# A change to a kernel

A Trainium2 kernel in raw Bass. Each change is traced through the code before it is run; then its result is given, and at the end why.

## The inputs

From the reference program:

~~~python
kernel_name = 'mk_audio_tower_d1_tok_audfeat1024_r4_b59509'
~~~

The reference program's inputs, by name, type and shape:

~~~text
x: float32 [64, 1, 750]
L0_tok_w1: float32 [32, 1, 15]
L0_tok_b1: float32 [32]
L0_tok_w2: float32 [64, 32, 7]
L0_tok_b2: float32 [64]
L0_tok_w3: float32 [256, 64, 9]
L0_tok_b3: float32 [256]
L0_tok_w4: float32 [256, 8, 3]
L0_tok_b4: float32 [256]
L0_tok_w5: float32 [256, 256, 1]
L0_tok_b5: float32 [256]
L0_tok_rope_freqs: float32 [8]
L0_tok_norm_w: float32 [256]
L0_attn_w_qkv: float32 [256, 3072]
L0_attn_w_out: float32 [1024, 256]
L0_attn_b_out: float32 [256]
L0_attn_ln_gamma: float32 [256]
L0_attn_ln_beta: float32 [256]
L0_ffn_Wg: float32 [256, 8]
L0_ffn_W1: float32 [8, 256, 512]
L0_ffn_W2: float32 [8, 512, 256]
~~~

## The kernel

This version passes the check below. Parts that the changes do not touch are left out, as marked.

~~~python
from contextlib import ExitStack
import concourse.bass as bass
from concourse import mybir
F32 = mybir.dt.float32
F32R = mybir.dt.float32r
BF16 = mybir.dt.bfloat16
ALU = mybir.AluOpType
ACT = mybir.ActivationFunctionType
AX = mybir.AxisListType
P = 128
CLIPS = 64
FRAMES = 5
DIM = 256
KC = DIM // P
HEADS, HEAD_DIM = 32, 32
INNER = HEADS * HEAD_DIM
HC = INNER // P
EXPERTS, HIDDEN = 8, 512
HK = HIDDEN // P
Q4 = 4
GROUP_CLIPS = 6
GT = GROUP_CLIPS * FRAMES
GROUPS = -(-CLIPS // GROUP_CLIPS)
STACKS = -(-GROUPS // Q4)
SLOTS = STACKS * P
TOK = GROUPS * GT
FULL_GROUPS = CLIPS // GROUP_CLIPS
REST_CLIPS = CLIPS - FULL_GROUPS * GROUP_CLIPS
C1, K1, S1, PAD1 = 32, 15, 8, 7
PER = 4
WINDOW = S1 * (PER - 1) + K1
L1 = 94
BLOCKS = 24
# ... lines 34 to 36 left out
PAIRS = (K3 + 1) // 2
H2_COLS = (PAD3 + L2) // 2 + 1
PARITIES = 2
BANK = 512
C1_STEP = BANK // CLIPS
C_PARTS = BLOCKS // C1_STEP
PAIR_COUNT = HC // 2
UNITS = STACKS * PAIR_COUNT
DEPTH = 3
SCOLS = 2 * GT
PROJ_BANK = 4
SHARED_PV = 3
OUT_BANK = (7, 3, 0)
TURN_BANK = (7, 7, 7)
UP_BANK = (1, 2, 3, 0)
ACC_BANK = (4, 5)
SHARE_BANK = (6, 7)
FINAL_BANK = (1, 2, 3)
REAL = CLIPS * FRAMES
TILE = GT * Q4
AHEAD = 2
LAG = 2
WARM = (5, 3, 20, 4, 3, 5)
RAW_SLOTS, SPLIT_SLOTS = 4, 3
ECOLS = KC * HIDDEN + HK * DIM
PIECES = 4
PIECE = ECOLS // PIECES
SCALE = float(HEAD_DIM) ** -0.5
PI = 3.14159265358979
TWO_PI_HI, TWO_PI_MID, TWO_PI_LO = 6.28125, 1.9353071693331003e-03, 1.025271e-11
ROUNDER = 12582912.0
LN_EPS, RMS_EPS, ATT_EPS, TOP_EPS = 1e-5, 1e-8, 1e-6, 1e-8
COL_B1, COL_B2, COL_B3, COL_B4, COL_FRAME, COL_FREQ, COL_PHASE, COL_SIGN, SMALL = 0, 1, 2, 4, 6, 7, 39, 71, 103
ROW_NORM, ROW_BOUT, ROW_GAMMA, ROW_BETA, ROW_B5, ROWS = range(6)
def unit_of(u):
    s, p = divmod(u, PAIR_COUNT)
    return s, p, min(Q4, GROUPS - Q4 * s)
def pv_bank(u):
    return 0 if u < SHARED_PV or u == UNITS - 2 else PROJ_BANK
def build(nc, xw, small, w2, w3, w45, rows, consts, w_qkv, w_out, W1, W2, out):
    with ExitStack() as ctx:
        def sb(name, shape, dt=F32, life=ctx):
            return life.enter_context(nc.sbuf_tensor(name, shape, dt))
        def sem(name):
            return ctx.enter_context(nc.semaphore(name))
        with ExitStack() as conv:
# ... lines 83 to 89 left out
            h4 = sb("h4", [P, KC, SLOTS], life=conv)
        raw = sb("raw", [P, RAW_SLOTS, ECOLS])
        w4_s = w45_s[:, 0:KC * 3 * P].rearrange("p (m j o) -> p m j o", m=KC, j=3)
        w5_s = w45_s[:, KC * 3 * P:].rearrange("p (k o) -> p k o", k=KC)
# ... lines 94 to 100 left out
        with ExitStack() as early:
            qkv_hi = sb("qkv_hi", [P, KC, 3 * INNER], F32R, life=early)
            qkv_lo = sb("qkv_lo", [P, KC, 3 * INNER], F32R, life=early)
        exp_hi = sb("exp_hi", [P, SPLIT_SLOTS, ECOLS], F32R)
        exp_lo = sb("exp_lo", [P, SPLIT_SLOTS, ECOLS], F32R)
        with ExitStack() as early:
            qT = sb("qT", [P, HC, TOK], life=early)
# ... lines 108 to 163 left out
        ps = ctx.enter_context(nc.psum_tensor("ps", [P, 8, BANK], F32))
# ... lines 165 to 167 left out
        ld_qkv = [sem(f"ld_qkv{i}") for i in range(6)]
        ld_raw = [sem(f"ld_raw{i}") for i in range(RAW_SLOTS)]
        pad_zero, end_zero = sem("pad_zero"), sem("end_zero")
        const_ready, prob_zero = sem("const_ready"), sem("prob_zero")
        conv1_mm, conv1_act = sem("conv1_mm"), sem("conv1_act")
        conv2_mm, conv2_act = sem("conv2_mm"), sem("conv2_act")
        conv3_mm, conv3_act = sem("conv3_mm"), sem("conv3_act")
        conv4_mm, conv4_act = sem("conv4_mm"), sem("conv4_act")
        conv5_mm, conv5_act = sem("conv5_mm"), sem("conv5_act")
        angle, sines, table_ready = sem("angle"), sem("sines"), sem("table_ready")
        gate_split, zeros_ready = sem("gate_split"), sem("zeros_ready")
        rope_part, rope_y = sem("rope_part"), sem("rope_y")
        squares, rstd_var = sem("squares"), sem("rstd_var")
        root = [sem(f"root{i}") for i in range(4)]
        stat_ready = [None] + [sem(f"stat_ready{i}") for i in range(1, 4)]
        mv_ready = [None] + [sem(f"mv_ready{i}") for i in range(1, 4)]
        h_ready = sem("h_ready")
        xn_ready, xT_mm, xT_high, xT_low = sem("xn_ready"), sem("xT_mm"), sem("xT_high"), sem("xT_low")
        raw_low_pool = sem("raw_low_pool")
        qkv_high, qkv_low, qkv_low_pool = sem("qkv_high"), sem("qkv_low"), sem("qkv_low_pool")
        proj_mm, proj_out = sem("proj_mm"), sem("proj_out")
        score_mm, s_max, s_shift, s_exp = sem("score_mm"), sem("s_max"), sem("s_shift"), sem("s_exp")
        s_sum, s_inv, s_norm, s_turn = sem("s_sum"), sem("s_inv"), sem("s_norm"), sem("s_turn")
        pv_mm, att_high, att_low, att_zero = sem("pv_mm"), sem("att_high"), sem("att_low"), sem("att_zero")
        out_mm, out_read, hb_ready = sem("out_mm"), sem("out_read"), sem("hb_ready")
        raw_high, raw_low = sem("raw_high"), sem("raw_low")
        gate_mm, g_step, g_exp, comb_ready = sem("gate_mm"), sem("g_step"), sem("g_exp"), sem("comb_ready")
        up_mm, relu_done, sq_done = sem("up_mm"), sem("relu_done"), sem("sq_done")
        hid_high, hid_low = sem("hid_high"), sem("hid_low")
        relu_out, down_mm = sem("relu_out"), sem("down_mm")
        sel_ready, root_ready, root_split = sem("sel_ready"), sem("root_ready"), sem("root_split")
        root_turned, spread_ready = sem("root_turned"), sem("spread_ready")
        spread_mm, share_out = sem("spread_mm"), sem("share_out")
        acc_out, final_mm, final_dve, final_act = sem("acc_out"), sem("final_mm"), sem("final_dve"), sem("final_act")
        stored, stored_act = sem("stored"), sem("stored_act")
        def v(s, *halves):
            return ("project", [("v", s, half) for half in halves])
        def qk(p, first=0, end=4):
            return ("project", [(kind, hc) for hc in (2 * p, 2 * p + 1) for kind in "qk"][first:end])
        plan = [v(0, 0), ("turn 1", 1), v(0, 1), ("turn 1", 2), qk(0), qk(1, 0, 1),
                ("scores", 0), qk(1, 1, 4), qk(2, 0, 1),
                ("scores", 1), qk(2, 1, 4), qk(3, 0, 1),
                ("scores", 2), qk(3, 1, 2), ("pv", 0), qk(3, 2, 4),
                ("scores", 3), v(1, 0), ("pv", 1), v(1, 1),
                ("scores", 4), v(2, 0), ("pv", 2), v(2, 1),
                ("scores", 5), ("pv", 3),
                ("scores", 6), ("pv", 4),
# ... lines 215 to 217 left out
                ("scores", 10), ("pv", 8),
                ("scores", 11), ("pv", 9), ("finish", 11), ("out", 0), ("pv", 10), ("pv", 11), ("residual", 0),
                ("normalize", 0), ("out", 1), ("turn 2", 0), ("residual", 1), ("normalize", 1), ("out", 2),
                ("turn 2", 1)]
        items = [it for what, some in plan if what == "project" for it in some]
        item_at = {it: i for i, it in enumerate(items)}
        def done_before(kind, step):
            return sum(what == kind for what, _ in plan[:plan.index(step)])
        piece_order = [4, 5, 0, 2, 1, 3]
        DVE_LOW = 4
        def piece_of(it):
            if it[0] == "v":
                return 4 + it[2]
            return (0 if it[0] == "q" else 2) + it[1] // 4
        split_after = {u: [] for u in range(UNITS)}
        for n in range(PIECES * (1 + SPLIT_SLOTS)):
            split_after[n if n < PIECES else PIECES + 1 + (n - PIECES) // 2].append(divmod(n, PIECES))
        late_first = [(SPLIT_SLOTS + 1, 0), (SPLIT_SLOTS + 1, 1)]
        late_after = {e: [] for e in range(EXPERTS)}
        for e in range(1, EXPERTS - 1):
            if e + 3 < EXPERTS:
                late_after[e] += [(e + 4, 0), (e + 4, 1)]
            if e + 1 >= SPLIT_SLOTS:
                late_after[e] += [(e + 2, 2), (e + 2, 3)]
        split_order = [it for some in (*split_after.values(), late_first, *late_after.values()) for it in some]
        def for_pool(j, piece):
            return j > SPLIT_SLOTS or (1 <= j and piece % 2 == 1)
        high_at = {it: i + 1 for i, it in enumerate(split_order)}
        low_at = {it: sum(for_pool(*o) == for_pool(*it) for o in split_order[:i + 1])
                  for i, it in enumerate(split_order)}
        def down_done(e):
            return KC * (e + 1)
        def steps_of(u):
            at = plan.index(("scores", u))
            end = plan.index(("scores", u + 1)) if u + 1 < UNITS else len(plan)
            return plan[at + 1:end]
        def moving(x, kc, first=0, end=GROUPS):
            return x[:, kc, :].rearrange("p (g t) -> p g t", t=32)[:, first:end, 0:GT]
        def compact(x, s):
            groups = min(Q4, GROUPS - Q4 * s)
            return x[:, :, GT * Q4 * s:GT * (Q4 * s + groups)].rearrange("p k (g t) -> p k g t", t=GT)
        def turned_ps(n, s, bank):
            src = ps[:, bank, 0:KC * P].rearrange("p (k i) -> p k i", k=KC)
            if n == 0:
                return src
            return src.rearrange("p k (g t) -> p k g t", t=32)[:, :, 0:min(Q4, GROUPS - Q4 * s), 0:GT]
        def turned_to(x, n, s):
            return x[:, :, P * s:P * (s + 1)] if n == 0 else compact(x, s)
        def up_at(n):
            return ps[:, UP_BANK[n % HK], 0:REAL]
        def share_ps(e):
            return ps[:, SHARE_BANK[e % 2], 0:REAL]
        def square_at(n):
            return up_at(n) if n >= AHEAD * HK else relu[:, n, :]
        def parts_ready(pe, e, part):
            for piece in (2 * part, 2 * part + 1):
                pe.wait_ge(raw_high, high_at[e + 1, piece])
                pe.wait_ge(raw_low_pool if for_pool(e + 1, piece) else raw_low, low_at[e + 1, piece])
        def pads(x):
            g = x.rearrange("p n (g t) -> p n g t", t=32)
            return g[:, :, 0:GROUPS, GT:], g[:, :, GROUPS, :]
        def product(pe, dst, pairs, start=True):
            for i, ((w_hi, w_lo), (x_hi, x_lo)) in enumerate(pairs):
                pe.matmul(dst, w_hi, x_hi, start=(start and i == 0), stop=False)
                pe.matmul(dst, w_hi, x_lo, start=False, stop=False)
                last = pe.matmul(dst, w_lo, x_hi, start=False, stop=(i == len(pairs) - 1))
            return last
        def att_copy(dst, u):
            s, p, quads = unit_of(u)
            base = pv_bank(u)
            d = dst[:, 2 * p:2 * p + 2, P * s:P * (s + 1)].rearrange("p c (q i) -> p q c i", q=Q4)
            a = ps[:, base:base + Q4, 0:SCOLS].rearrange("p q (c t) -> p q c t", t=GT)
            return d[:, 0:quads, :, 0:GT], a[:, 0:quads]
        out_rows = out.rearrange("b t d -> (b t) d")
        block = ctx.enter_context(nc.Block())
        @block.sync
        def _(sp):
            for c in range(C_PARTS):
                a = slice(P + BANK * c if c else 0, P + BANK * (c + 1))
                sp.dma_start(xw_s[:, a], xw[:, a]).then_inc(ld_x[c], 16)
                if c == 0:
                    sp.dma_start(small_s[:], small).then_inc(ld_small, 16)
            sp.dma_start(w2_s[:], w2).then_inc(ld_w2, 16)
            sp.dma_start(w3_s[:], w3).then_inc(ld_w3, 16)
            qkv_v = w_qkv.rearrange("(k p) n -> p k n", p=P)
            def load_qkv(some):
                for i in some:
                    a = slice(BANK * i, BANK * (i + 1))
                    sp.dma_start(qkv_raw[:, :, a], qkv_v[:, :, a]).then_inc(ld_qkv[i], 16)
            load_qkv(piece_order[0:2])
            sp.dma_start(w45_s[:], w45).then_inc(ld_w45, 16)
            sp.dma_start(rows_s[:].rearrange("p a b -> p (a b)"), rows.broadcast_to([P, ROWS * DIM])).then_inc(ld_rows, 16)
            load_qkv(piece_order[2:6])
            sp.dma_start(consts_s[:], consts).then_inc(ld_consts, 16)
            sp.wait_ge(conv5_mm, STACKS)
            for j in range(EXPERTS + 1):
                slot = j % RAW_SLOTS
                if j >= RAW_SLOTS:
                    for piece in range(PIECES):
                        it = (j - RAW_SLOTS, piece)
                        sp.wait_ge(raw_high, high_at[it])
                        sp.wait_ge(raw_low_pool if for_pool(*it) else raw_low, low_at[it])
                if j == 0:
                    sp.dma_start(raw[:, slot, :].rearrange("p (k d) -> p k d", k=HC),
                                 w_out.rearrange("(k p) d -> p k d", p=P)).then_inc(ld_raw[slot], 32)
                    continue
                e = j - 1
                sp.dma_start(raw[:, slot, 0:KC * HIDDEN].rearrange("p (k n) -> p k n", k=KC),
                             W1[e].rearrange("(k p) n -> p k n", p=P)).then_inc(ld_raw[slot], 16)
                sp.dma_start(raw[:, slot, KC * HIDDEN:].rearrange("p (k n) -> p k n", k=HK),
                             W2[e].rearrange("(k p) n -> p k n", p=P)).then_inc(ld_raw[slot], 16)
            for i in (0, 2):
                sp.wait_ge(final_dve, i // 2 + 1)
                n = min(P, REAL - P * i)
                sp.dma_start(out_rows[P * i:P * i + n, :], out_s[0:n, i, :]).then_inc(stored, 16)
            sp.wait_ge(stored, 32)
            sp.wait_ge(stored_act, 16)
        @block.tensor
        def _(pe):
            def keep_warm(n, bank, columns=BANK):
                for _ in range(n):
                    pe.matmul(ps[:, bank, 0:columns], zeros[:, 0:P], zeros[:, 0:columns], start=True, stop=True)
# ... lines 340 to 360 left out
            for m in range(KC):
                dst = ps[:, 6 + m, 0:FRAMES * CLIPS].rearrange("p (t b) -> p t b", b=CLIPS)
                for odd in range(PARITIES):
                    for j in range(PAIRS):
                        rows_ = slice(0, P if odd or j < PAIRS - 1 else C2)
                        first = S3 * odd // 2 + j
                        frames = FRAMES // 2 + 1 - odd
# ... lines 368 to 388 left out
            def turn(n, s, bank):
                pe.wait_ge(xn_ready, STACKS * n + s + 1)
                for k in range(KC):
                    mm = pe.transpose(ps[:, bank, P * k:P * (k + 1)], xn[:, s, P * k:P * (k + 1)], ident_s)
                mm.then_inc(xT_mm, 1)
            def split_ready(n):
                pe.wait_ge(xT_high, n)
                pe.wait_ge(xT_low, n)
            def project(some):
                for it in some:
                    i = item_at[it]
                    piece = piece_order.index(piece_of(it)) + 1
                    pe.wait_ge(qkv_high, piece)
                    if piece <= DVE_LOW:
                        pe.wait_ge(qkv_low, piece)
                    else:
                        pe.wait_ge(qkv_low_pool, piece - DVE_LOW)
                    if i >= 4:
                        pe.wait_ge(proj_out, i - 3)
                    bank = PROJ_BANK + i % 4
                    if it[0] == "v":
                        _, s, half = it
                        at = 2 * INNER + half * BANK
                        mm = product(pe, ps[:, bank, :],
                                     [((xT_hi[:, k, P * s:P * (s + 1)], xT_lo[:, k, P * s:P * (s + 1)]),
                                       (qkv_hi[:, k, at:at + BANK], qkv_lo[:, k, at:at + BANK])) for k in range(KC)])
                    else:
                        at = (0 if it[0] == "q" else INNER) + it[1] * P
                        mm = product(pe, ps[:, bank, 0:TOK],
                                     [((qkv_hi[:, k, at:at + P], qkv_lo[:, k, at:at + P]),
                                       (moving(xT_hi, k), moving(xT_lo, k))) for k in range(KC)])
                    mm.then_inc(proj_mm, 1)
            def scores(u):
# ... lines 422 to 426 left out
                shared = min(SHARED_PV, done_before("pv", ("scores", u)))
                if shared and u <= SHARED_PV + 2:
                    pe.wait_ge(att_high, shared)
                    pe.wait_ge(att_low, shared)
# ... lines 431 to 433 left out
                for hcl in range(2):
                    for q in range(quads):
                        g = Q4 * s + q
                        for b in range(Q4):
                            rows_ = slice(32 * b, 32 * b + 32)
                            mm = pe.matmul(ps[32 * q:32 * q + GT, b, GT * hcl:GT * (hcl + 1)],
                                           qT[rows_, 2 * p + hcl, GT * g:GT * (g + 1)],
# ... lines 441 to 443 left out
            def pv(u):
                s, p, quads = unit_of(u)
                pe.wait_ge(s_turn, u + 1)
                if p == 0:
                    pe.wait_ge(proj_out, item_at[("v", s, 1)] + 1)
                if quads == Q4 and done_before("out", ("pv", u)):
                    pe.wait_ge(out_read, done_before("out", ("pv", u)))
                if u < SHARED_PV:
                    pe.wait_ge(s_shift, done_before("scores", ("pv", u)))
                elif u == SHARED_PV:
                    pe.wait_ge(proj_out, len(items))
                elif u == UNITS - 2:
                    pe.wait_ge(s_shift, UNITS)
                else:
                    pe.wait_ge(att_high, u if u < UNITS - 2 else u - 1)
                    pe.wait_ge(att_low, u if u < UNITS - 2 else u - 1)
                base = pv_bank(u)
                for hcl in range(2):
# ... lines 462 to 469 left out
            def out_project(s):
                pe.wait_ge(att_high, PAIR_COUNT * (s + 1))
                pe.wait_ge(att_low, PAIR_COUNT * (s + 1))
                if s == 0:
                    pe.wait_ge(raw_high, PIECES)
                    pe.wait_ge(raw_low, PIECES)
                if OUT_BANK[s] == 7:
                    with_quad_3 = min(done_before("pv", ("out", s)), (GROUPS // Q4) * PAIR_COUNT)
                    pe.wait_ge(att_high, with_quad_3)
                    pe.wait_ge(att_low, with_quad_3)
                else:
                    pe.wait_ge(s_shift, UNITS)
                a = slice(P * s, P * (s + 1))
                dst = ps[:, OUT_BANK[s], 0:DIM]
                pe.matmul(dst, ones_s[:], rows_s[0:1, ROW_BOUT, :], start=True, stop=False)
# ... lines 485 to 491 left out
            for what, arg in plan:
                if what == "turn 1":
                    turn(0, arg, arg)
                elif what == "project":
                    if arg[0] == ("q", 0):
                        split_ready(STACKS)
                    if arg[0][0] == "v":
                        split_ready(arg[0][1] + 1)
                    project(arg)
                elif what == "scores":
                    if arg == 0:
                        pe.wait_ge(const_ready, 2)
                    scores(arg)
                elif what == "pv":
                    pv(arg)
                elif what == "turn 2":
                    pe.wait_ge(out_read, 1)
                    if arg:
                        split_ready(STACKS + arg)
                        keep_warm(WARM[4], 5)
                    turn(1, arg, TURN_BANK[arg])
                elif what == "out":
                    out_project(arg)
            def up(e, first=0, end=REAL):
                parts_ready(pe, e, 0)
                slot = e % SPLIT_SLOTS
                for m in range(HK):
                    n = HK * e + m
                    if HK <= n <= AHEAD * HK + HK - 1:
                        pe.wait_ge(relu_out, n - HK + 1)
                    elif n >= HK:
                        pe.wait_ge(hid_low, n - HK + 1)
                    if n == 3:
                        pe.wait_ge(out_read, STACKS)
                    pairs = []
                    for k in range(KC):
                        at = k * HIDDEN + P * m
                        pairs.append(((exp_hi[:, slot, at:at + P], exp_lo[:, slot, at:at + P]),
                                      (xT_hi[:, k, first:end], xT_lo[:, k, first:end])))
                    mm = product(pe, ps[:, UP_BANK[m], first:end], pairs)
                    if end == REAL:
                        mm.then_inc(up_mm, 1)
            def gate(s):
                a = slice(TILE * s, TILE * (s + 1))
                product(pe, ps[0:TILE, SHARE_BANK[0], EXPERTS * s:EXPERTS * (s + 1)],
                        [((xT_hi[:, k, a], xT_lo[:, k, a]), (gate_hi[:, k, :], gate_lo[:, k, :]))
                         for k in range(KC)]).then_inc(gate_mm, 1)
            def turn_roots():
                pe.wait_ge(root_split, 2)
                for s in range(STACKS):
                    mm = pe.transpose(ps[0:2 * EXPERTS, SHARE_BANK[1], TILE * s:TILE * (s + 1)],
                                      croot_rl[0:TILE, s, :].bitcast(F32), ident_s[0:TILE, 0:TILE])
                mm.then_inc(root_turned, 1)
            def spread(e):
                pe.wait_ge(spread_ready, 1)
                if e == 0:
                    pe.wait_ge(sel_ready, 1)
                if 2 <= e < 2 + AHEAD:
                    pe.wait_ge(relu_done, HK * (e - 1))
                elif e >= 2:
                    pe.wait_ge(share_out, e - 2 - AHEAD + 1)
                pe.matmul(share_ps(e), sel_s[0:2 * EXPERTS, e, :], spread_in[0:2 * EXPERTS, 0:REAL],
                          start=True, stop=True).then_inc(spread_mm, 1)
            def down(e, m, some=range(HK)):
                if m == 0:
                    parts_ready(pe, e, 1)
                slot = e % SPLIT_SLOTS
                for k in some:
                    n = HK * e + k
                    pe.wait_ge(hid_high, n + 1)
                    pe.wait_ge(hid_low, n + 1)
                    at = KC * HIDDEN + k * DIM + P * m
                    w_hi, w_lo = exp_hi[:, slot, at:at + P], exp_lo[:, slot, at:at + P]
                    x_hi, x_lo = hid_hi[:, n % (2 * HK), 0:REAL], hid_lo[:, n % (2 * HK), 0:REAL]
                    dst = ps[:, ACC_BANK[m], 0:REAL]
                    pe.matmul(dst, w_hi, x_hi, start=False, stop=False)
                    pe.matmul(dst, w_hi, x_lo, start=False, stop=False)
                    last = (e == EXPERTS - 1 and k == HK - 1)
                    mm = pe.matmul(dst, w_lo, x_hi, start=False, stop=last)
                    if k == HK - 1:
# ... lines 572 to 587 left out
            def turn_out(m):
                pe.wait_ge(acc_out, m + 1)
                for i in range(STACKS):
                    n = min(P, REAL - P * i)
                    mm = pe.transpose(ps[0:n, FINAL_BANK[i], P * m:P * (m + 1)], acc_s[:, m, P * i:P * i + n], ident_s)
                    if m == KC - 1:
                        mm.then_inc(final_mm, 1)
# ... lines 595 to 625 left out
        def _(act):
# ... lines 627 to 664 left out
            def turned(n, s, bank):
                act.wait_ge(xT_mm, STACKS * n + s + 1)
                act.activation(turned_to(xT_hi, n, s), turned_ps(n, s, bank), ACT.Copy).then_inc(xT_high, 1)
            def copy_out(some):
                for it in some:
                    i = item_at[it]
                    act.wait_ge(proj_mm, i + 1)
                    bank = PROJ_BANK + i % 4
                    if it[0] == "v":
                        dst, src = v_s[:, it[1], BANK * it[2]:BANK * (it[2] + 1)], ps[:, bank, :]
                    else:
                        dst, src = (qT if it[0] == "q" else kT)[:, it[1], :], ps[:, bank, 0:TOK]
                    act.activation(dst, src, ACT.Copy).then_inc(proj_out, 1)
            def exponentials(u):
                act.wait_ge(s_shift, u + 1)
                e = prob[:, u % DEPTH, :, 0:GT]
                act.activation(e, e, ACT.Exp, scale=SCALE).then_inc(s_exp, 1)
            def attended(u):
                act.wait_ge(pv_mm, u + 1)
                if u == 0:
                    act.wait_ge(att_zero, 1)
                dst, src = att_copy(att_hi, u)
                act.activation(dst, src, ACT.Copy).then_inc(att_high, 1)
            def split(j, piece):
                act.wait_ge(ld_raw[j % RAW_SLOTS], 32 * (j // RAW_SLOTS + 1))
                if j >= 1:
                    if j <= SPLIT_SLOTS:
                        act.wait_ge(proj_mm, len(items))
                    elif piece < PIECES // 2:
                        act.wait_ge(up_mm, HK * (j - SPLIT_SLOTS))
                    else:
                        act.wait_ge(down_mm, down_done(j - SPLIT_SLOTS - 1))
                a = slice(PIECE * piece, PIECE * (piece + 1))
                dst = wout_hi[:].rearrange("p k d -> p (k d)") if j == 0 else exp_hi[:, (j - 1) % SPLIT_SLOTS, :]
                act.activation(dst[:, a], raw[:, j % RAW_SLOTS, a], ACT.Copy).then_inc(raw_high, 1)
            def follow(steps):
                for what, arg in steps:
                    if what == "project":
                        copy_out(arg)
                    elif what == "turn 1":
                        turned(0, arg, arg)
                    elif what == "pv":
                        attended(arg)
                    elif what == "turn 2":
                        turned(1, arg, TURN_BANK[arg])
            turned(0, 0, 0)
            follow(plan[:plan.index(("scores", 0))])
            for u in range(UNITS):
                exponentials(u)
                follow(steps_of(u))
                for j, piece in split_after[u]:
                    split(j, piece)
            turned(1, 2, TURN_BANK[2])
            act.wait_ge(g_step, 3)
            act.activation(logit[0:TILE], logit[0:TILE], ACT.Exp).then_inc(g_exp, 1)
            for n in range(AHEAD * HK):
                act.wait_ge(up_mm, n + 1)
                act.activation(relu[:, n, :], up_at(n), ACT.Relu).then_inc(relu_out, 1)
                if HK <= n < HK + len(late_first):
                    split(*late_first[n - HK])
            for e in range(EXPERTS):
                for m in range(HK):
                    n = HK * e + m
                    act.wait_ge(relu_done, n + 1)
                    if e >= 2:
                        act.wait_ge(down_mm, down_done(e - 2))
                    act.activation(hid_hi[:, n % (2 * HK), :], relu[:, n % (2 * HK), :], ACT.Square).then_inc(hid_high, 1)
                    act.activation(square_at(n), relu[:, n % (2 * HK), :], ACT.Square).then_inc(sq_done, 1)
                    if m < len(late_after[e]):
                        split(*late_after[e][m])
            for m in range(KC):
                act.wait_ge(down_mm, down_done(EXPERTS - 1) - KC + m + 1)
                act.activation(acc_s[:, m, :], ps[:, ACC_BANK[m], 0:REAL], ACT.Copy).then_inc(acc_out, 1)
            act.wait_ge(final_mm, 2)
            act.activation(out_s[:, 1, :], ps[:, FINAL_BANK[1], 0:DIM], ACT.Copy).then_inc(final_act, 1)
            act.wait_ge(final_act, 1)
            act.dma_start(out_rows[P:2 * P, :], out_s[:, 1, :]).then_inc(stored_act, 16)
        @block.gpsimd
        def _(pool):
            pool.memset(h1[:, 0:CLIPS], 0.0).then_inc(pad_zero, 1)
            pool.memset(h2[:, 0:PAD3 // 2, :], 0.0)
            pool.memset(h2[:, H2_COLS - 1:, :], 0.0).then_inc(pad_zero, 1)
            pool.memset(h3[:, :, 0:FRAMES + 2:FRAMES + 1, :], 0.0).then_inc(pad_zero, 1)
            pool.memset(h4[:], 0.0).then_inc(pad_zero, 1)
            pool.memset(ones_s[:], 1.0).then_inc(const_ready, 1)
            pool.memset(power[:], -0.5)
            pool.memset(half_s[:], 0.5)
            pool.memset(gprob[:], -1.0)
            pool.memset(gfind[:], -1.0)
            pool.memset(prob[:], 0.0).then_inc(prob_zero, 1)
            for n, i in list(enumerate(piece_order))[DVE_LOW:]:
                a = slice(BANK * i, BANK * (i + 1))
                pool.wait_ge(qkv_high, n + 1)
                pool.tensor_tensor(qkv_lo[:, :, a], qkv_raw[:, :, a], qkv_hi[:, :, a].bitcast(F32), ALU.subtract)\
                    .then_inc(qkv_low_pool, 1)
            n_root = [0]
            def inverse_root(kind, s, src, scale, eps):
                pool.tensor_scalar(var[:, kind, s:s + 1], src, scale, eps, ALU.mult, ALU.add).then_inc(rstd_var, 1)
                n_root[0] += 1
                pool.wait_ge(rstd_var, n_root[0])
                pool.tensor_tensor(rstd[:, kind, s:s + 1], var[:, kind, s:s + 1], power[:, 0:1], ALU.pow)\
                    .then_inc(root[kind], 1)
            def rms_root(s):
                pool.wait_ge(squares, s + 1)
                inverse_root(0, s, ssq[:, s:s + 1], 1.0 / DIM, RMS_EPS)
            def ln_root(kind, s):
                pool.wait_ge(mv_ready[kind], s + 1)
                inverse_root(kind, s, mv[:, kind - 1, s, 1:2], 1.0, ATT_EPS if kind == 2 else LN_EPS)
            rms_root(0)
            rms_root(1)
# ... lines 775 to 779 left out
            pool.tensor_copy(maskq_s[:], maskq_f)
            pool.tensor_copy(maskk_s[:], maskk_f).then_inc(const_ready, 1)
            pool.wait_ge(conv5_mm, STACKS)
            pool.tensor_copy(sel_s[:], pick_s[:, :, None].broadcast_to([P, EXPERTS, P])).then_inc(sel_ready, 1)
            pool.wait_ge(qkv_low, DVE_LOW)
            pool.wait_ge(qkv_low_pool, len(piece_order) - DVE_LOW)
            for x in (att_hi, att_lo):
                for pad in pads(x[:].bitcast(F32)):
                    ms = pool.memset(pad, 0.0)
            ms.then_inc(att_zero, 1)
            for s in range(STACKS):
                pool.tensor_tensor(hb[:, s, :], h[:, s, :], rows_s[:, ROW_BETA, :], ALU.add).then_inc(hb_ready, 1)
            def normed(u):
                pool.wait_ge(s_inv, u + 1)
                e = prob[:, u % DEPTH, :, 0:GT]
                pool.tensor_tensor(e, e, ssum[:, u % DEPTH, :, None].broadcast_to([P, Q4 * 2, GT]), ALU.mult)\
                    .then_inc(s_norm, 1)
            def split(j, piece):
                a = slice(PIECE * piece, PIECE * (piece + 1))
                slot = (j - 1) % SPLIT_SLOTS
                pool.wait_ge(raw_high, PIECES * j + piece + 1)
                pool.tensor_tensor(exp_lo[:, slot, a], raw[:, j % RAW_SLOTS, a], exp_hi[:, slot, a].bitcast(F32),
                                   ALU.subtract).then_inc(raw_low_pool, 1)
            for u in range(UNITS):
                if u:
                    normed(u - 1)
                    for j, piece in split_after[u - 1]:
                        if for_pool(j, piece):
                            split(j, piece)
                for what, arg in steps_of(u):
                    if what == "out" and arg < STACKS - 1:
                        ln_root(2, arg)
                    elif what == "residual":
                        ln_root(3, arg)
                    elif what == "finish":
                        normed(arg)
            ln_root(2, 2)
            ln_root(3, 2)
            for j, piece in late_first:
                split(j, piece)
            pool.wait_ge(comb_ready, 1)
            pool.tensor_tensor(croot[0:TILE], comb[0:TILE],
                               half_s[0:TILE, 0:1, None].broadcast_to([TILE, STACKS, EXPERTS]), ALU.pow)\
                .then_inc(root_ready, 1)
            for e in range(EXPERTS):
                for j, piece in late_after[e]:
                    split(j, piece)
        @block.vector
        def _(dve):
# ... lines 829 to 833 left out
            def angle_step(ins):
                n_angle[0] += 1
                ins.then_inc(angle, 1)
                dve.wait_ge(angle, n_angle[0])
# ... lines 838 to 848 left out
            def round_qkv(n):
                a = slice(BANK * piece_order[n], BANK * (piece_order[n] + 1))
                dve.wait_ge(ld_qkv[piece_order[n]], 16)
                dve.tensor_copy(qkv_hi[:, :, a], qkv_raw[:, :, a]).then_inc(qkv_high, 1)
            def rest_qkv(n):
                a = slice(BANK * piece_order[n], BANK * (piece_order[n] + 1))
                dve.wait_ge(qkv_high, n + 1)
                dve.tensor_tensor(qkv_lo[:, :, a], qkv_raw[:, :, a], qkv_hi[:, :, a].bitcast(F32), ALU.subtract)\
                   .then_inc(qkv_low, 1)
# ... lines 858 to 866 left out
            def rope_products(s):
                dve.wait_ge(conv5_act, s + 1)
                x, a, b = (t[:, s, :].rearrange("p (h d) -> p h d", d=16) for t in (x5, ropa, ropb))
                dve.tensor_tensor(a, x, cos_b, ALU.mult).then_inc(rope_part, 1)
                for i in range(2):
                    dve.tensor_tensor(b[:, :, i::2], x[:, :, 1 - i::2], sin_b[:, :, i::2], ALU.mult).then_inc(rope_part, 1)
            def rope_sum(s):
                dve.wait_ge(rope_part, 3 * (s + 1))
                dve.tensor_tensor(ropa[:, s, :], ropa[:, s, :], ropb[:, s, :], ALU.add).then_inc(rope_y, 1)
            def rms(s):
                dve.wait_ge(rope_y, s + 1)
                dve.wait_ge(root[0], s + 1)
                dve.scalar_tensor_tensor(out=h[:, s, :], in0=ropa[:, s, :], scalar=rstd[:, 0, s:s + 1],
                                         in1=rows_s[:, ROW_NORM, :], op0=ALU.mult, op1=ALU.mult).then_inc(h_ready, 1)
            def moments(kind, s, src, ready, count):
                dve.wait_ge(ready, count)
                dve.bn_stats(stats[:, s, :], src[:, s, :]).then_inc(stat_ready[kind], 1)
                dve.wait_ge(stat_ready[kind], s + 1)
                dve.bn_aggr(mv[:, kind - 1, s, :], stats[:, s, :]).then_inc(mv_ready[kind], 1)
            def normalize(kind, s):
                dve.wait_ge(root[kind], s + 1)
                dve.wait_ge(mv_ready[kind], s + 1)
                dve.tensor_scalar(xn[:, s, :], h[:, s, :], mv[:, kind - 1, s, 0:1], rstd[:, kind, s:s + 1],
                                  ALU.subtract, ALU.mult).then_inc(xn_ready, 1)
            def turned(n, s, bank):
                dve.wait_ge(xT_high, STACKS * n + s + 1)
                dve.tensor_tensor(turned_to(xT_lo, n, s), turned_ps(n, s, bank), turned_to(xT_hi, n, s).bitcast(F32),
                                  ALU.subtract).then_inc(xT_low, 1)
# ... lines 895 to 915 left out
            def top(u):
                dve.wait_ge(score_mm, u + 1)
                src = ps[:, 0:Q4, 0:SCOLS].rearrange("p b (c t) -> p b c t", t=GT)
                dve.tensor_reduce(smax[:, u % DEPTH].rearrange("p (b c) -> p b c", b=Q4), src, AX.X, ALU.max).then_inc(s_max, 1)
            def shift(u):
                dve.wait_ge(s_max, u + 1)
                if u == 0:
                    dve.wait_ge(prob_zero, 1)
                if u >= DEPTH:
                    dve.wait_ge(s_turn, u - DEPTH + 1)
                src = ps[:, 0:Q4, 0:SCOLS].rearrange("p b (c t) -> p b c t", t=GT)
                m = smax[:, u % DEPTH].rearrange("p (b c) -> p b c", b=Q4)
                dst = prob[:, u % DEPTH].rearrange("p (b c) t -> p b c t", b=Q4)[:, :, :, 0:GT]
                dve.tensor_tensor(dst, src, m[:, :, :, None].broadcast_to([P, Q4, 2, GT]), ALU.subtract).then_inc(s_shift, 1)
            def sums(u):
                dve.wait_ge(s_exp, u + 1)
                dve.tensor_reduce(ssum[:, u % DEPTH], prob[:, u % DEPTH, :, 0:GT], AX.X, ALU.add).then_inc(s_sum, 1)
            def inverse(u):
                dve.wait_ge(s_sum, u + 1)
                dve.reciprocal(ssum[:, u % DEPTH], ssum[:, u % DEPTH]).then_inc(s_inv, 1)
            def turn_probs(u):
                dve.wait_ge(s_norm, u + 1)
                if u >= DEPTH:
                    dve.wait_ge(pv_mm, u - DEPTH + 1)
                dve.transpose(probT[:, u % DEPTH].rearrange("p c t -> p (c t)"),
                              prob[:, u % DEPTH].rearrange("p c t -> p (c t)")).then_inc(s_turn, 1)
            def attended(u):
                dve.wait_ge(att_high, u + 1)
                (dst, src), (hi, _) = att_copy(att_lo, u), att_copy(att_hi, u)
                dve.tensor_tensor(dst, src, hi.bitcast(F32), ALU.subtract).then_inc(att_low, 1)
            def split(j, piece):
                dve.wait_ge(raw_high, PIECES * j + piece + 1)
                a = slice(PIECE * piece, PIECE * (piece + 1))
                if j == 0:
                    dst, hi = wout_lo[:].rearrange("p k d -> p (k d)"), wout_hi[:].rearrange("p k d -> p (k d)")
                else:
                    dst, hi = exp_lo[:, (j - 1) % SPLIT_SLOTS, :], exp_hi[:, (j - 1) % SPLIT_SLOTS, :]
                dve.tensor_tensor(dst[:, a], raw[:, j % RAW_SLOTS, a], hi[:, a].bitcast(F32), ALU.subtract)\
                   .then_inc(raw_low, 1)
            def centred(s):
                out_s = ps[:, OUT_BANK[s], 0:DIM]
                dve.wait_ge(out_mm, s + 1)
                dve.bn_stats(stats[:, s, :], out_s).then_inc(stat_ready[2], 1)
                dve.wait_ge(stat_ready[2], s + 1)
                dve.bn_aggr(mv[:, 1, s, :], stats[:, s, :]).then_inc(mv_ready[2], 1)
                dve.wait_ge(mv_ready[2], s + 1)
                dve.scalar_tensor_tensor(out=ropa[:, s, :], in0=out_s, scalar=mv[:, 1, s, 0:1],
                                         in1=rows_s[:, ROW_GAMMA, :], op0=ALU.subtract, op1=ALU.mult).then_inc(out_read, 1)
            def residual(s):
                dve.wait_ge(out_read, s + 1)
                dve.wait_ge(root[2], s + 1)
                dve.wait_ge(hb_ready, s + 1)
                dve.scalar_tensor_tensor(out=h[:, s, :], in0=ropa[:, s, :], scalar=rstd[:, 2, s:s + 1],
                                         in1=hb[:, s, :], op0=ALU.mult, op1=ALU.add).then_inc(h_ready, 1)
                moments(3, s, h, h_ready, STACKS + s + 1)
            for u in range(UNITS):
# ... lines 972 to 975 left out
                if u >= 1:
                    inverse(u - 1)
                    for j, piece in split_after[u - 1]:
                        if not for_pool(j, piece):
                            split(j, piece)
                    turn_probs(u - 1)
                for what, arg in steps_of(u):
                    if what == "pv":
                        attended(arg)
                    elif what == "out":
                        centred(arg)
                    elif what == "residual":
                        residual(arg)
                    elif what == "normalize":
                        normalize(3, arg)
                    elif what == "turn 2":
                        turned(1, arg, TURN_BANK[arg])
                    elif what == "finish":
                        sums(arg)
                        inverse(arg)
# ... lines 996 to 999 left out
            def gate():
                n_gate = [0]
                def step(ins):
                    n_gate[0] += 1
                    ins.then_inc(g_step, 1)
                    dve.wait_ge(g_step, n_gate[0])
                def wide(x):
                    return x[0:TILE, :, None].broadcast_to([TILE, STACKS, EXPERTS])
                dve.wait_ge(gate_mm, STACKS)
                step(dve.tensor_copy(logit[0:TILE].rearrange("p s e -> p (s e)"), ps[0:TILE, SHARE_BANK[0], 0:STACKS * EXPERTS]))
                step(dve.tensor_reduce(gmax[0:TILE], logit[0:TILE], AX.X, ALU.max))
                step(dve.tensor_tensor(logit[0:TILE], logit[0:TILE], wide(gmax), ALU.subtract))
                dve.wait_ge(g_exp, 1)
                step(dve.tensor_reduce(gsum[0:TILE], logit[0:TILE], AX.X, ALU.add))
                step(dve.reciprocal(gsum[0:TILE], gsum[0:TILE]))
                probs = gprob[0:TILE, :, 0:EXPERTS]
                step(dve.tensor_tensor(probs, logit[0:TILE], wide(gsum), ALU.mult))
                for s in range(STACKS):
                    step(dve.max(gtop[0:TILE, s, :], gprob[0:TILE, s, 0:EXPERTS]))
                step(dve.tensor_copy(gfind[0:TILE, :, 0:2], gtop[0:TILE, :, 0:2]))
                for s in range(STACKS):
                    step(dve.match_replace(gleft[0:TILE, s, :], gfind[0:TILE, s, :], gprob[0:TILE, s, :], -2.0))
                step(dve.tensor_tensor(comb[0:TILE], gleft[0:TILE, :, 0:EXPERTS], probs, ALU.not_equal))
                step(dve.tensor_tensor(comb[0:TILE], comb[0:TILE], probs, ALU.mult))
                step(dve.tensor_tensor(gsum[0:TILE], gtop[0:TILE, :, 0], gtop[0:TILE, :, 1], ALU.add))
                step(dve.tensor_scalar(gsum[0:TILE], gsum[0:TILE], TOP_EPS, None, ALU.add))
                step(dve.reciprocal(gsum[0:TILE], gsum[0:TILE]))
                dve.tensor_tensor(comb[0:TILE], comb[0:TILE], wide(gsum), ALU.mult).then_inc(comb_ready, 1)
            def rise(n):
                if n < AHEAD * HK:
                    dve.wait_ge(relu_out, n + 1)
                    dve.wait_ge(spread_mm, n // HK + 1)
                    dve.tensor_tensor(relu[:, n, :], share_ps(n // HK), relu[:, n, :], ALU.mult).then_inc(relu_done, 1)
                    return
                e = n // HK
                if n % HK == 0:
                    dve.wait_ge(spread_mm, e + 1)
                    dve.wait_ge(relu_done, HK * (e - 1))
                    dve.tensor_copy(share[:, e % 2, :], share_ps(e)).then_inc(share_out, 1)
                    dve.wait_ge(share_out, e - AHEAD + 1)
                dve.wait_ge(up_mm, n + 1)
                dve.wait_ge(sq_done, n - 2 * HK + 1)
                dve.wait_ge(hid_low, n - 2 * HK + 1)
                dve.scalar_tensor_tensor(out=relu[:, n % (2 * HK), :], in0=up_at(n), scalar=0.0, in1=share[:, e % 2, :],
                                         op0=ALU.max, op1=ALU.mult).then_inc(relu_done, 1)
            def low_part(n):
                dve.wait_ge(sq_done, n + 1)
                dve.wait_ge(hid_high, n + 1)
                if n >= 2 * HK:
                    dve.wait_ge(down_mm, down_done(n // HK - 2))
                dve.tensor_tensor(hid_lo[:, n % (2 * HK), :], square_at(n), hid_hi[:, n % (2 * HK), :].bitcast(F32),
                                  ALU.subtract).then_inc(hid_low, 1)
            gate()
            dve.wait_ge(root_ready, 1)
            dve.tensor_copy(croot_rl[0:TILE, :, 0:EXPERTS], croot[0:TILE]).then_inc(root_split, 1)
            dve.wait_ge(root_split, 1)
            dve.tensor_tensor(croot_rl[0:TILE, :, EXPERTS:], croot[0:TILE],
                              croot_rl[0:TILE, :, 0:EXPERTS].bitcast(F32), ALU.subtract).then_inc(root_split, 1)
            dve.wait_ge(root_turned, 1)
            dve.tensor_copy(spread_in[0:2 * EXPERTS, 0:REAL], ps[0:2 * EXPERTS, SHARE_BANK[1], 0:REAL]).then_inc(spread_ready, 1)
            for n in range(HK * EXPERTS + LAG):
                if n < HK * EXPERTS:
                    rise(n)
                if n >= LAG:
                    low_part(n - LAG)
            for i in (0, 2):
                n = min(P, REAL - P * i)
                dve.wait_ge(final_mm, i + 1)
                dve.tensor_copy(out_s[0:n, i, :], ps[0:n, FINAL_BANK[i], 0:DIM]).then_inc(final_dve, 1)
_OUT = ((CLIPS, FRAMES, DIM), "float32")
def kernel(**inputs):
    import numpy as np
    import concourse.bacc as bacc
    from concourse.bass_utils import run_bass_kernel_spmd
    a = {k: np.ascontiguousarray(v) for k, v in inputs.items()}
    f = np.float32
    arrays = {}
    x = a["x"][:, 0, :]
    padded = np.zeros((CLIPS, PER * S1 * (BLOCKS - 1) + WINDOW + PAD1), f)
    padded[:, PAD1:PAD1 + x.shape[1]] = x
    windows = np.stack([padded[:, PER * S1 * w:PER * S1 * w + WINDOW].T for w in range(BLOCKS)], 1)
    w = np.zeros((WINDOW, PER, C1), f)
    for i in range(PER):
        w[S1 * i:S1 * i + K1, i, :] = a["L0_tok_w1"][:, 0, :].T
    arrays["xw"] = np.concatenate([w.reshape(WINDOW, P), windows.reshape(WINDOW, BLOCKS * CLIPS)], 1)
    slot = np.arange(P)
# ... lines 1086 to 1088 left out
    small[:, COL_SIGN:COL_SIGN + 32] = np.concatenate([np.ones(16, f), np.tile(np.array([-1.0, 1.0], f), 8)])
# ... lines 1090 to 1094 left out
    small[:, COL_B1] = np.tile(a["L0_tok_b1"], PER)
    small[:, COL_B2] = np.tile(a["L0_tok_b2"], 2)
    small[:, COL_B3:COL_B3 + 2] = a["L0_tok_b3"].reshape(KC, P).T
    small[:, COL_B4:COL_B4 + 2] = a["L0_tok_b4"].reshape(KC, P).T
    small[:, COL_FREQ:COL_FREQ + 32] = np.tile(np.repeat(a["L0_tok_rope_freqs"], 2), 2)
# ... lines 1100 to 1121 left out
    pick[:2 * EXPERTS] = np.tile(np.eye(EXPERTS, dtype=f), (2, 1))
# ... lines 1123 to 1129 left out
    for name, value in arrays.items():
        sent[f"in_{name}"] = np.ascontiguousarray(value)
        args.append(nc.dram_tensor(f"in_{name}", value.shape, mybir.dt.from_np(value.dtype), kind="ExternalInput").ap())
    out = nc.dram_tensor("out_tokens", _OUT[0], mybir.dt.from_np(np.dtype(_OUT[1])), kind="ExternalOutput").ap()
    build(nc, *args, out)
    return run_bass_kernel_spmd(nc, [sent], core_ids=[0]).results[0]["out_tokens"]
~~~

## The check

Each version is built for the chip and then run in the instruction-level simulator with its race detector on. The run must end, and the outputs must be finite and agree with the reference within bounds. A version can fail by a data race, a semaphore race, a deadlock, NaN or inf, wrong values, a read of memory that it has not written, or a refusal by the build. The simulator fills memory that was never written with NaN and refuses most reads of bytes that still belong to an earlier tile. The race detector takes semaphore waits and drains, with what follows from them, as order. Queue order serves between TensorE's matmuls and transposes, except in the row-tile case below; on another engine it does not order a compute instruction's write after an earlier compute instruction's read, whatever the distance. It also counts as data races, when nothing orders them, two engines on one PSUM bank and 32-partition quadrant, reads included; two matmuls from different row tiles of one tiling mode into one bank and quadrant; and two Pool instructions in which different Q7 cores both read or both write the same 16 partitions, the cores being counted from each operand's start partition. A wait on an engine's compute instruction covers its earlier compute instructions. Most reads of SBUF or PSUM bytes last written under another tensor's name are refused, padding included.

## Change 1, to the kernel above

~~~diff
--- before.py
+++ after.py
@@ -191,6 +191,7 @@
         pv_mm, att_high, att_low, att_zero = sem("pv_mm"), sem("att_high"), sem("att_low"), sem("att_zero")
         out_mm, out_read, hb_ready = sem("out_mm"), sem("out_read"), sem("hb_ready")
         raw_high, raw_low = sem("raw_high"), sem("raw_low")
+        raw_high_dve = sem("raw_high_dve")
         gate_mm, g_step, g_exp, comb_ready = sem("gate_mm"), sem("g_step"), sem("g_exp"), sem("comb_ready")
         up_mm, relu_done, sq_done = sem("up_mm"), sem("relu_done"), sem("sq_done")
         hid_high, hid_low = sem("hid_high"), sem("hid_low")
@@ -235,14 +236,19 @@
         late_first = [(SPLIT_SLOTS + 1, 0), (SPLIT_SLOTS + 1, 1)]
         late_after = {e: [] for e in range(EXPERTS)}
         for e in range(1, EXPERTS - 1):
+            if e + 1 >= SPLIT_SLOTS:
+                late_after[e] += [(e + 2, 2), (e + 2, 3)]
             if e + 3 < EXPERTS:
                 late_after[e] += [(e + 4, 0), (e + 4, 1)]
-            if e + 1 >= SPLIT_SLOTS:
-                late_after[e] += [(e + 2, 2), (e + 2, 3)]
+        def late_with(n):
+            some, m = late_after[n // HK], n % HK + len(late_after[n // HK]) - HK
+            return some[m:m + 1] if m >= 0 else []
         split_order = [it for some in (*split_after.values(), late_first, *late_after.values()) for it in some]
         def for_pool(j, piece):
             return j > SPLIT_SLOTS or (1 <= j and piece % 2 == 1)
-        high_at = {it: i + 1 for i, it in enumerate(split_order)}
+        def by_dve(j, piece):
+            return j > SPLIT_SLOTS and piece < PIECES // 2
+        high_at = {it: sum(by_dve(*o) == by_dve(*it) for o in split_order[:i + 1]) for i, it in enumerate(split_order)}
         low_at = {it: sum(for_pool(*o) == for_pool(*it) for o in split_order[:i + 1])
                   for i, it in enumerate(split_order)}
         def down_done(e):
@@ -271,7 +277,7 @@
             return up_at(n) if n >= AHEAD * HK else relu[:, n, :]
         def parts_ready(pe, e, part):
             for piece in (2 * part, 2 * part + 1):
-                pe.wait_ge(raw_high, high_at[e + 1, piece])
+                pe.wait_ge(raw_high_dve if by_dve(e + 1, piece) else raw_high, high_at[e + 1, piece])
                 pe.wait_ge(raw_low_pool if for_pool(e + 1, piece) else raw_low, low_at[e + 1, piece])
         def pads(x):
             g = x.rearrange("p n (g t) -> p n g t", t=32)
@@ -315,7 +321,7 @@
                 if j >= RAW_SLOTS:
                     for piece in range(PIECES):
                         it = (j - RAW_SLOTS, piece)
-                        sp.wait_ge(raw_high, high_at[it])
+                        sp.wait_ge(raw_high_dve if by_dve(*it) else raw_high, high_at[it])
                         sp.wait_ge(raw_low_pool if for_pool(*it) else raw_low, low_at[it])
                 if j == 0:
                     sp.dma_start(raw[:, slot, :].rearrange("p (k d) -> p k d", k=HC),
@@ -690,8 +696,6 @@
                 if j >= 1:
                     if j <= SPLIT_SLOTS:
                         act.wait_ge(proj_mm, len(items))
-                    elif piece < PIECES // 2:
-                        act.wait_ge(up_mm, HK * (j - SPLIT_SLOTS))
                     else:
                         act.wait_ge(down_mm, down_done(j - SPLIT_SLOTS - 1))
                 a = slice(PIECE * piece, PIECE * (piece + 1))
@@ -720,8 +724,6 @@
             for n in range(AHEAD * HK):
                 act.wait_ge(up_mm, n + 1)
                 act.activation(relu[:, n, :], up_at(n), ACT.Relu).then_inc(relu_out, 1)
-                if HK <= n < HK + len(late_first):
-                    split(*late_first[n - HK])
             for e in range(EXPERTS):
                 for m in range(HK):
                     n = HK * e + m
@@ -730,8 +732,9 @@
                         act.wait_ge(down_mm, down_done(e - 2))
                     act.activation(hid_hi[:, n % (2 * HK), :], relu[:, n % (2 * HK), :], ACT.Square).then_inc(hid_high, 1)
                     act.activation(square_at(n), relu[:, n % (2 * HK), :], ACT.Square).then_inc(sq_done, 1)
-                    if m < len(late_after[e]):
-                        split(*late_after[e][m])
+                    for it in late_with(n):
+                        if not by_dve(*it):
+                            split(*it)
             for m in range(KC):
                 act.wait_ge(down_mm, down_done(EXPERTS - 1) - KC + m + 1)
                 act.activation(acc_s[:, m, :], ps[:, ACC_BANK[m], 0:REAL], ACT.Copy).then_inc(acc_out, 1)
@@ -797,7 +800,7 @@
             def split(j, piece):
                 a = slice(PIECE * piece, PIECE * (piece + 1))
                 slot = (j - 1) % SPLIT_SLOTS
-                pool.wait_ge(raw_high, PIECES * j + piece + 1)
+                pool.wait_ge(raw_high_dve if by_dve(j, piece) else raw_high, high_at[j, piece])
                 pool.tensor_tensor(exp_lo[:, slot, a], raw[:, j % RAW_SLOTS, a], exp_hi[:, slot, a].bitcast(F32),
                                    ALU.subtract).then_inc(raw_low_pool, 1)
             for u in range(UNITS):
@@ -1049,7 +1052,14 @@
                     dve.wait_ge(down_mm, down_done(n // HK - 2))
                 dve.tensor_tensor(hid_lo[:, n % (2 * HK), :], square_at(n), hid_hi[:, n % (2 * HK), :].bitcast(F32),
                                   ALU.subtract).then_inc(hid_low, 1)
+            def round_late(j, piece):
+                dve.wait_ge(ld_raw[j % RAW_SLOTS], 32 * (j // RAW_SLOTS + 1))
+                dve.wait_ge(up_mm, HK * (j - SPLIT_SLOTS))
+                a = slice(PIECE * piece, PIECE * (piece + 1))
+                dve.tensor_copy(exp_hi[:, (j - 1) % SPLIT_SLOTS, a], raw[:, j % RAW_SLOTS, a]).then_inc(raw_high_dve, 1)
             gate()
+            for j, piece in late_first:
+                round_late(j, piece)
             dve.wait_ge(root_ready, 1)
             dve.tensor_copy(croot_rl[0:TILE, :, 0:EXPERTS], croot[0:TILE]).then_inc(root_split, 1)
             dve.wait_ge(root_split, 1)
@@ -1062,6 +1072,9 @@
                     rise(n)
                 if n >= LAG:
                     low_part(n - LAG)
+                for it in late_with(n) if n < HK * EXPERTS else []:
+                    if by_dve(*it):
+                        round_late(*it)
             for i in (0, 2):
                 n = min(P, REAL - P * i)
                 dve.wait_ge(final_mm, i + 1)
~~~

### Trace

1. The diff, hunk by hunk.
   - A semaphore `raw_high_dve` is added.
   - `late_after[e]` lists `(e + 2, 2..3)` before `(e + 4, 0..1)`. `late_with(n)` is new. `by_dve` marks j > 3, piece < 2. `high_at` now counts per engine.
   - `parts_ready` (PE), the SP reload wait and Pool's `split` choose between `raw_high` and `raw_high_dve`.
   - ACT's `split` loses the `up_mm` branch. The relu loop loses the `late_first` splits. The expert loop takes `late_with(n)` without DVE pieces.
   - DVE gains `round_late`: a copy from `raw` to `exp_hi`, called for `late_first` after `gate()` and then from the main loop.

2. Lists by hand. ECOLS = 2·512 + 4·256 = 2048 and PIECE = 512, so pieces 0 and 1 are W1 and pieces 2 and 3 are W2. `late_after`: [1] = (5,0),(5,1); [2] = (4,2),(4,3),(6,0),(6,1); [3] = (5,2),(5,3),(7,0),(7,1); [4] = (6,2),(6,3),(8,0),(8,1); [5] = (7,2),(7,3); [6] = (8,2),(8,3). `late_with`: four entries land on n%4 = 0..3, two entries on n%4 = 2,3, and an empty list gives m < 0 and nothing. Every piece is issued exactly once.

3. Do the counts match the issue order? ACT increments `raw_high` 16 times for j = 0..3, then (4,2) = 17 at n=8, (4,3) = 18 at n=9, (5,2) = 19 at n=12, up to (8,3) = 26 at n=27. DVE increments: (4,0) = 1, (4,1) = 2, (5,0) = 3 at n=6, (5,1) = 4 at n=7, (6,0) = 5 at n=10, (7,0) = 7 at n=14, (8,0) = 9 at n=18, (8,1) = 10 at n=19. `high_at`, filtered over `split_order`, gives the same numbers. Pool walks `late_first` and then `late_after[e]`, so (4,0) = 7, (4,1) = 8, (5,0) = 9, (5,1) = 10, (4,2) = 11, (4,3) = 12, which is `low_at`. DVE's old `split` keeps `PIECES * j + piece + 1`; it serves only j ≤ 3, where `high_at` has those values. Each semaphore has one incrementing engine, so no wait can be met by a foreign increment.

4. Can `round_late` overwrite `exp_hi` that is still read? For (4,0) the slot is 3 % 3 = 0, last holding j=1. PE `up(0)` reads it; `dve.wait_ge(up_mm, HK * (j - SPLIT_SLOTS))` waits for 4. The other readers are the low-part subtractions of (1,0) on DVE and (1,1) on Pool. `parts_ready` in `up(0)` waits for both low counters, so they reach DVE through `up_mm`. The old ACT write reaches it likewise. For (7,0), slot 0 again, 16 covers `up(3)`, which waited for (4,0) and (4,1). For (8,0), slot 1, 20 covers `up(4)`. Every case is ordered.

5. Does Pool's `exp_lo` write lose its protection with ACT's deleted wait? Pool now waits on `raw_high_dve`, incremented after DVE's wait on `up_mm` and `ld_raw`; both follow. For pieces 2 and 3 Pool waits on `raw_high`, behind ACT's `down_mm` wait of `down_done(j - 4)`. The low write keeps an order after PE's reads.

6. Can `raw` be refilled under DVE's read? The j=8 load into slot 0 waits `raw_high_dve` ≥ 1 and 2, `raw_high` ≥ 17 and 18, and `raw_low_pool` ≥ 7, 8, 11, 12. That covers all readers of j=4. On the other side, `ld_raw[0]` ≥ 64 for j=4 and 96 for j=8 are full totals at 32 per load. The Trainium skill's DMA page says only the full count shows the data landed; these waits ask for it.

7. Is the start a deadlock? After `gate()` DVE waits for `up_mm` ≥ 4 before it makes `root_split`, which `turn_roots` needs. So `up(0)` must be issued before `turn_roots`. PE's call order lies in lines left out. What is printed: `up(0)` needs only splits of j=1, transposed data and `out_read`; its four banks need no relu. ACT's relu for n < 8 precedes any share, and the wait of up 4..11 is on `relu_out` rather than a DVE counter, which fits both experts running ahead of the gate. ACT supplies `g_exp` before its relus. No printed line makes `up(0)` depend on the roots. Pool meets `late_first` before `comb_ready`, and DVE rounds those pieces before waiting on `root_ready`, so that pair has no cycle.

8. Do the main-loop stops close a cycle?
   - n=6: (5,0) needs `up_mm` 8. `rise(6)` already needed `relu_out` 7, hence up 7; the last piece of `up(1)` needs only `relu_out` 4.
   - n=10: needs 12, and `rise(10)` needed 11. Up n=11 needs `relu_out` 8, from ACT alone.
   - n=14: needs 16. Up n=15 waits `hid_low` ≥ 12; DVE has finished `low_part(12)`, so 13 is on its way.
   - n=18: needs 20. Up n=19 waits `hid_low` ≥ 16, and `low_part(16)` has been issued.
   
   In each case `up` runs its four m without other PE work between.

9. The n=18 stop also needs `ld_raw[0]` ≥ 96, hence (4,2) and (4,3) split. ACT does them at n=8 and 9, needing `relu_done` 10 and `down_mm` ≥ 2, which ACT's e=2 already awaits. Pool reaches them after (5,0) and (5,1), rounded by DVE at n=6 and 7. SP's j=5..7 loads wait only for j=1..3. No part waits on DVE at n=18.

10. Do the later W2 pieces still arrive in time? (7,2) at n=22 waits `down_done(3)` = 8, and e=5 on ACT already waits for that. (8,2) at n=26 waits `down_done(4)`, likewise awaited at e=6. `down(6)` and `down(7)` need them only with hidden tiles 24 and later. Pool's reordered list puts the W2 pair first, which ACT also issues earlier, so Pool meets no producer that waits on it.

11. Is the new operand legal? `tensor_copy` goes from F32 SBUF to F32R SBUF with [128, 512] on both sides, starting at partition 0; `round_qkv` uses the same types. The low part is computed from the DVE-rounded value, so the sum of high and low still represents the weight. No SBUF or PSUM space is added.

12. Weighing. The riskiest access is DVE's write to `exp_hi` while PE may still read the slot; `dve.wait_ge(up_mm, HK * (j - SPLIT_SLOTS))` closes it, and `parts_ready` carries the earlier low-part reads. The remaining uncertainty is PE's unseen order around `turn_roots`. The printed lines show no fault, so the forecast is that the version passes.

Verdict before the run: it passes the check (chance of passing: 88 in 100).

### Result

The version passed the check. It also gave the right result on a Trainium2 chip.

## Why change 1 passed

A near version deadlocked:

~~~text
DeadlockException: Deadlock detected!
simulate(): machine quiescent with 30 timeline(s) still parked — deadlock:
  core 0 I-126: parked on SemWait { wait: SyncWait { sync_type: semaphore, id: 201, ant_name: Some("final_dve"), wait_mode: sem_ge_imm, wait_value: Some(1), wait_reg: None }, receive_overhead_ns: 0 }
  core 0 I-1652: parked on SemWait { wait: SyncWait { sync_type: semaphore, id: 189, ant_name: Some("hid_low"), wait_mode: sem_ge_imm, wait_value: Some(12), wait_reg: None }, receive_overhead_ns: 29 }
[cut]
~~~

From that version to this one:

~~~diff
--- before.py
+++ after.py
@@ -237,8 +237,11 @@
         late_after = {e: [] for e in range(EXPERTS)}
         for e in range(1, EXPERTS - 1):
+            if e + 1 >= SPLIT_SLOTS:
+                late_after[e] += [(e + 2, 2), (e + 2, 3)]
             if e + 3 < EXPERTS:
                 late_after[e] += [(e + 4, 0), (e + 4, 1)]
-            if e + 1 >= SPLIT_SLOTS:
-                late_after[e] += [(e + 2, 2), (e + 2, 3)]
+        def late_with(n):
+            some, m = late_after[n // HK], n % HK + len(late_after[n // HK]) - HK
+            return some[m:m + 1] if m >= 0 else []
         split_order = [it for some in (*split_after.values(), late_first, *late_after.values()) for it in some]
         def for_pool(j, piece):
@@ -730,6 +733,7 @@
                     act.activation(hid_hi[:, n % (2 * HK), :], relu[:, n % (2 * HK), :], ACT.Square).then_inc(hid_high, 1)
                     act.activation(square_at(n), relu[:, n % (2 * HK), :], ACT.Square).then_inc(sq_done, 1)
-                    if m < len(late_after[e]) and not by_dve(*late_after[e][m]):
-                        split(*late_after[e][m])
+                    for it in late_with(n):
+                        if not by_dve(*it):
+                            split(*it)
             for m in range(KC):
                 act.wait_ge(down_mm, down_done(EXPERTS - 1) - KC + m + 1)
@@ -1069,6 +1073,7 @@
                 if n >= LAG:
                     low_part(n - LAG)
-                if n < HK * EXPERTS and n % HK < len(late_after[n // HK]) and by_dve(*late_after[n // HK][n % HK]):
-                    round_late(*late_after[n // HK][n % HK])
+                for it in late_with(n) if n < HK * EXPERTS else []:
+                    if by_dve(*it):
+                        round_late(*it)
             for i in (0, 2):
                 n = min(P, REAL - P * i)
~~~

The weak place is where DVE's queue stops in `round_late` on `dve.wait_ge(up_mm, HK * (j - SPLIT_SLOTS))`, because PE may need a later DVE `hid_low` to get there. What keeps it right is the order of `late_after`, with the W2 pair first, so that a list of four gives its W1 pair at `n % HK` = 2 and 3. `late_with` leaves the lists of four where they were and only moves the lists of two to the end of their expert's trips.

In the near version, `late_after[3]` began with (7,0), issued at `n % HK` = 0, so at n=12. It needs `up_mm` 16, the end of `up(3)`. By n=12 DVE has issued `low_part(10)`, so `hid_low` stops at 11. PE tile 15 needs `hid_low` n - HK + 1 = 12, made by `low_part(11)` at n=13, behind the stop.

The message shows a timeline parked on `hid_low` 12. I-1652 is likely that wait in `up`; `down` for tile 11 asks for the same value, and its place in PE's order is left out. The `final_dve` wait of I-126 is only SP at the end.

Here (7,0) comes at n=14 after `low_part(12)`: `hid_low` reaches 13. (8,0), at n=18, needs `up_mm` 20 and tile 19 needs 16; 17 is reached. The rule comes from the code: an in-order queue must not wait for a result that needs its own later instruction.

The trace in hindsight. The forecast was right. Step 8 decided it: at n=14 "up n=15 waits `hid_low` ≥ 12", with `low_part(12)` already issued, asks for the count, 12, on which the near version stopped. Step 7 rested on left-out lines, the place of `turn_roots` among PE's calls; the pass settles that doubt about the start. Step 8 also did not see which PE work precedes `up(3)` and `up(4)`. Step 12 named the `exp_hi` write as riskiest, while the narrow margin was the one counted in step 8.

To carry over. When work that waits on one engine is moved into another engine's in-order loop, check at each trip that the awaited count needs no instruction which the waiting engine issues only later. Here that meant comparing `up_mm` with the `hid_low` already issued.
